# A change to a kernel

A Trainium2 kernel in raw Bass. Each change is traced through the code before it is run; then its result is given, and at the end why.

## The inputs

From the reference program:

~~~python
kernel_name = 'mk_xattn_ffn_d1_seqx_r8_7d4d0a'
~~~

The reference program's inputs, by name, type and shape:

~~~text
x: float32 [32, 128, 128]
ctx_1024: float32 [32, 128, 128]
L0_xattn_W_qkv: float32 [128, 3072]
L0_xattn_W_out: float32 [1024, 128]
L0_xattn_b_out: float32 [128]
L0_ffn_Wg: float32 [16, 128]
L0_ffn_bg: float32 [16]
L0_ffn_Wgu: float32 [16, 128, 256]
L0_ffn_bgu: float32 [16, 256]
L0_ffn_Wd: float32 [16, 128, 128]
L0_ffn_bd: float32 [16, 128]
~~~

## The kernel

This version passes the check below. Parts that the changes do not touch are left out, as marked.

~~~python
from contextlib import ExitStack
import concourse.bass as bass
from concourse import mybir
F32 = mybir.dt.float32
F16 = mybir.dt.float16
I32 = mybir.dt.int32
U32 = mybir.dt.uint32
ALU = mybir.AluOpType
ACT = mybir.ActivationFunctionType
AX = mybir.AxisListType
P = 128
HI, LO = 0, 1
# ... lines 13 to 18 left out
def xattn_moe_kernel(nc, x, ctx, W_qkv, W_out, b_out, Wg, bg, Wgu, bgu, Wd, bd, out):
    NB, S, D = x.shape
    INNER = W_out.shape[0]
    NE = Wg.shape[0]
    DH = 64
    NH = INNER // DH
    PAIRS = NB // 2
# ... lines 26 to 29 left out
    ROOM = TOK + P
    ROW = P + 2
    BLOCKS = 2 * TOK // P + NE
    BPAIRS = BLOCKS // 2
    NBUF = 12
# ... lines 35 to 37 left out
    places = nc.dram_tensor("places", [NE * ROOM + P, ROW], F32, kind="Internal").ap()
# ... lines 39 to 42 left out
    with es:
        def sb(name, shape, dt=F32):
            return es.enter_context(nc.sbuf_tensor(name, shape, dt))
        def sem(name):
            return es.enter_context(nc.semaphore(name))
        banks = [es.enter_context(nc.psum_tensor(f"bank{i}", [P, 512], F32)) for i in range(8)]
        score_bank = banks[0:2]
        pt_bank, o_bank, qk_bank, misc_bank, ot_bank, out_bank = banks[2:8]
# ... lines 51 to 57 left out
        w_qkv = sb("w_qkv", [P, 2, 3 * INNER], F16)
# ... lines 59 to 82 left out
        ones16 = sb("ones16", [P, P], F16)
# ... lines 84 to 86 left out
        row_no = sb("row_no", [P, NB, 2], I32)
# ... lines 88 to 98 left out
        zeros = sb("zeros", [P, 512])
        qkf = sb("qkf", [P, 2, 512])
# ... lines 101 to 112 left out
        rstd2 = sb("rstd2", [P, 2])
        y = sb("y", [P, 2, D])
        yT = sb("yT", [P, 256])
# ... lines 116 to 122 stand in the diff
        picked = sb("picked", [P, 4, NE])
        slots = sb("slots", [P, 2, 4], U32)
        denom = sb("denom", [P, 2])
        payload = sb("payload", [P, 2, 2, 2, ROW])
# ... lines 127 to 135 left out
        blocks_i = sb("blocks_i", [P, NE], I32)
# ... lines 137 to 140 left out
        expert_groups = sb("expert_groups", [1, GROUPS], I32)
        block_starts = sb("block_starts", [1, P // 2], I32)
        first_starts = sb("first_starts", [1, P // 2])
        ends = sb("ends", [1, NE], I32)
        names = """carrier in_small in_wo in_wd in_wgu
# ... lines 146 to 156 stand in the diff
        s = {n: sem("s_" + n) for n in names}
        block_in = [sem(f"s_block_in{i}") for i in range(NBUF)]
        scattered = [sem(f"s_scattered{i}") for i in range(2)]
# ... lines 160 to 164 left out
        def wait(eng, name, value):
            if not isinstance(value, int) or value > 0:
                eng.wait_ge(s[name], value)
        def wait_alone(eng, name, value):
            wait(eng, name, value)
            if not isinstance(value, int):
                eng.sem_inc(s["carrier"], 1)
        def live(p, r, lag):
            return not isinstance(p, int) or 0 <= p * STEPS + r - lag < ALLQ
        def pair_live(q):
            return not isinstance(q, int) or 0 <= q < PAIRS
        USES = {"YT": -2, "LG": -2, "V0": 1, "V1": 1, "RANK": -2, "PREP": 2, "V2": 1, "V3": 1}
        ORDER = list(USES)
        SPREADS = {(0, "LG"): (2, 1), (0, "RANK"): (3, 2), (PAIRS - 2, "PREP"): (5, 2)}
        def misc_before(p, item):
            if not isinstance(p, int):
                return p * len(ORDER) + (misc_before(2, item) - 2 * len(ORDER))
            before = [(pp, it) for pp in range(p) for it in ORDER]
# ... lines 183 to 189 stand in the diff
        def over_pairs(eng, body):
            for p in range(PAIRS + 2):
                body(p, p % 2)
        STAGES = 5
        def block_live(q, lag):
            return not isinstance(q, int) or 0 <= q - lag < BPAIRS
# ... lines 196 to 210 left out
        gu_bank, ht_bank, d_bank, table_bank = banks[2:4], banks[4:6], banks[6:8], banks[7]
# ... lines 212 to 283 left out
        def _(act):
# ... lines 285 to 291 left out
            def scale_ctx(q):
                wait(act, "prep_mm", q)
                nc.scalar.activation(xhat[:, 1, :, :], ctx_sb[:, bass.ds(q * 2, 2), :], ACT.Copy,
                                     scale=scale_to[:, 1:2]).then_inc(s["ctx_ok"], 1)
            def normal_rows(q):
                wait(act, "prep_mm", q)
                wait(act, "shift_ok", q - 1)
                for j in range(2):
                    nc.scalar.activation(xhat[:, 0, j, :], x_sb[:, q * 2 + j, :], ACT.Identity, bias=shift[:, j:j + 1],
                                         scale=rstd[:, j:j + 1]).then_inc(s["xhat_ok"], 1)
            act.wait_ge(s["scales"], 1)
            scale_ctx(0)
            for c in range(3):
                third = slice(c * INNER, (c + 1) * INNER)
                nc.scalar.activation(w_qkv[:, HI, third], stage[:, third], ACT.Copy, scale=scale_to[:, 0:1]).then_inc(s["w_hi"], 1)
                if c == 0:
                    act.wait_ge(s["prep_mm"], 1)
                    nc.scalar.activation(xT[:, 0, HI, :], misc_bank[:, :], ACT.Copy).then_inc(s["prep_hi"], 1)
# ... lines 310 to 320 stand in the diff
                nc.scalar.activation(v[:, par, HI, k // 2, 8 * (k % 2):8 * (k % 2) + 8, 0:DH],
                                     bank[:, :].rearrange("p (h d) -> p h d", h=8), ACT.Copy).then_inc(s["v_hi"], 1)
            for t in range(8):
                act.wait_ge(s["qk_mm"], t + 1)
                nc.scalar.activation(qk_item(0, t, HI).rearrange("p i n -> p (i n)"), first_bank[t % 2][:, :],
                                     ACT.Copy).then_inc(s["first_high"], 1)
                if t >= 4:
                    v_high(0, 0, t - 4, first_v_bank[t % 2])
                if t == 5:
                    act.wait_ge(s["prep_mm"], 2)
                    nc.scalar.activation(xT[:, 1, HI, :], ot_bank[:, :], ACT.Copy).then_inc(s["prep_hi"], 1)
# ... lines 332 to 335 left out
            def weights_high(p, r):
                if (p, r) == (0, 2):
                    act.wait_ge(s["scales"], 2)
                    nc.scalar.activation(w_out[:, HI].rearrange("p b n -> p (b n)"), stage[:, 3 * INNER:4096], ACT.Copy,
                                         scale=scale_to[:, 2:3]).then_inc(s["wo_hi"], 1)
                if (p, r) == (0, 6):
                    act.wait_ge(s["scales2"], 1)
                    act.wait_ge(s["in_wd"], 16)
                    nc.scalar.activation(w_d[:, HI, :, :].rearrange("p e n -> p (e n)"), stage[:, 0:NE * D], ACT.Copy,
                                         scale=scale_to[:, 3:4]).then_inc(s["d_hi"], 1)
                k = gu_chunk(p, r)
                if k is not None:
                    act.wait_ge(s["scales2"], 2)
                    e4, half = slice(4 * (k % 4), 4 * (k % 4) + 4), k // 4
                    nc.scalar.activation(w_gu[:, HI, e4, half * P:(half + 1) * P], gu_stage[:, half, e4], ACT.Copy,
                                         scale=scale_to[:, 5:6]).then_inc(s["gu_hi"], 1)
            def steps(p, par):
                for r in range(STEPS):
                    n = p * STEPS + r
                    if live(p, r, 6):
                        wait(act, "ot_mm", n - 5)
                        wait(act, "out_mm", n - 7)
                        nc.scalar.activation(oT[:, r % 2, HI, :], ot_bank[:, 0:256], ACT.Copy).then_inc(s["ot_hi"], 1)
                    if live(p, r, 1):
                        b = (r + 1) % 2
                        wait(act, "qmax_ok", n)
                        nc.scalar.activation(nbias[:, b, :], qmax[:, b, :], ACT.Copy, scale=bias_scale).then_inc(s["nbias_ok"], 1)
                        wait(act, "nbias_ok", n)
                        wait(act, "pt_mm", n - 2)
                        for k in range(4):
# ... lines 366 to 374 stand in the diff
                        nc.scalar.activation(pT[:, r % 2, HI, :], pt_bank[:, :], ACT.Copy).then_inc(s["pt_hi"], 1)
                    if pair_live(p + 1):
# ... lines 377 to 385 stand in the diff
                        nc.scalar.activation(xT[:, par, HI, :], misc_bank[:, :], ACT.Copy).then_inc(s["prep_hi"], 1)
                    if ORDER[r] == "YT" and pair_live(p - 2):
                        wait(act, "yT_mm", p - 1)
                        nc.scalar.activation(yT[:, :], misc_bank[:, 0:256], ACT.Copy).then_inc(s["misc_free"], 1)
                    if isinstance(p, int):
# ... lines 391 to 395 left out
            def expert_steps(q, u, i):
                if block_live(q, 5):
                    wait(act, "d_mm", q - 4)
                    wait_sent(act, q, u, i, 5 + NZ)
                    for t in range(2):
                        nc.scalar.activation(z[:, (u - 5) % NZ, t, :], d_bank[(u + 1) % 2][:, t * P:(t + 1) * P], ACT.Copy,
                                             scale=rows_in[:, (u + NBUF - 5) % NBUF, t, P:P + 1]).then_inc(s["z_ok"], 1)
                if block_live(q, 0):
                    wait(act, "t_mm", q + 1)
                    wait(act, "gu_mm", q - 1)
                    nc.scalar.activation(bT[:, u % 2].rearrange("p a b c -> p (a b c)"), t_bank[u % 2][:, 0:512],
                                         ACT.Copy).then_inc(s["t_ok"], 1)
                if block_live(q, 3):
                    wait(act, "ht_mm", q - 2)
                    wait(act, "d_mm", q - 4)
                    nc.scalar.activation(hT[:, (u + 1) % 2, HI, :], ht_bank[(u + 1) % 2][:, 0:256], ACT.Copy).then_inc(s["ht_hi"], 1)
# ... lines 412 to 421 left out
        def _(pool):
# ... lines 423 to 435 left out
            nc.gpsimd.memset(v[:, :, LO, :, :, DH:VW], 0.0).then_inc(s["ones_v"], 1)
            def inverse_root(ready, count, mean_var, ve, rs, done, adds):
                wait_alone(pool, ready, count)
                nc.gpsimd.tensor_scalar(ve[:, :], mean_var[:, :, 1], EPS, None, ALU.add).then_inc(s["pool_add"], 1)
                wait(pool, "pool_add", adds)
                nc.gpsimd.tensor_tensor(rs[:, :], ve[:, :], minus_half[:, :], ALU.pow).then_inc(s[done], 1)
            def row_shift(q):
                nc.gpsimd.tensor_tensor(under[:, :], zeros[:, 0:2], mv[:, :, 0], ALU.subtract).then_inc(s["under_ok"], 1)
                wait(pool, "rstd_ok", q + 1)
                wait(pool, "under_ok", q - 1)
                nc.gpsimd.tensor_tensor(shift[:, :], under[:, :], rstd[:, :], ALU.mult).then_inc(s["shift_ok"], 1)
            def add_b_out(q):
                wait(pool, "xhat_ok", q * 2 + 2)
                for j in range(2):
                    nc.gpsimd.tensor_tensor(x_sb[:, q * 2 + j, :], x_sb[:, q * 2 + j, :], bout_bc[:, :],
                                            ALU.add).then_inc(s["x_bias"], 1)
# ... lines 452 to 455 left out
            nc.gpsimd.iota(row_no[:, :, :], pattern=[[P, NB], [TOK, 2]], base=0, channel_multiplier=1).then_inc(s["consts"], 1)
            nc.gpsimd.iota(part_no[:, :], pattern=[[0, 1]], base=0, channel_multiplier=1,
                           allow_small_or_imprecise_dtypes=True).then_inc(s["consts"], 1)
            nc.gpsimd.memset(blank[:, 0:P + 1], 0.0).then_inc(s["blank_ok"], 1)
# ... lines 460 to 481 stand in the diff
                return p * 2 + (adds_before(2) - 4)
# ... lines 483 to 489 stand in the diff
                        inverse_root("stat_agg", p * 2 + 6, mv, var_eps, rstd, "rstd_ok", adds)
                        row_shift(p + 2)
                    if r == 4 and pair_live(p + 2):
                        add_b_out(p + 2)
                    if r == 6 and pair_live(p - 1):
                        adds = adds + 1
                        inverse_root("stat2_agg", p * 2, mv2, var_eps2, rstd2, "rstd2_ok", adds)
                    if r == 7 and pair_live(p - 1):
                        for j in range(2):
# ... lines 499 to 516 stand in the diff
            def send(q, u, i):
                if block_live(q, 5):
                    for t in range(2):
                        wait_alone(pool, "z_ok", q * 2 - 9 + t)
                        to = rows_in[:, (u + NBUF - 5) % NBUF, t, P + 1:ROW].bitcast(U32)
                        nc.gpsimd.indirect_dma_start(
                            out=results, out_offset=bass.IndirectOffsetOnAxis(ap=to, axis=0),
                            in_=z[:, (u - 5) % NZ, t, :], in_offset=None,
# ... lines 525 to 527 left out
        def _(dve):
# ... lines 529 to 568 left out
                nc.vector.tensor_tensor(xT[:, par, LO, :], bank[:, :], xT[:, par, HI, :], ALU.subtract).then_inc(s["misc_free"], 1)
            def v_low(q, par, k, bank=misc_bank):
                wait(dve, "v_hi", q * 4 + k + 1)
                heads = slice(8 * (k % 2), 8 * (k % 2) + 8)
                nc.vector.tensor_tensor(v[:, par, LO, k // 2, heads, 0:DH], bank[:, :].rearrange("p (h d) -> p h d", h=8),
                                        v[:, par, HI, k // 2, heads, 0:DH], ALU.subtract).then_inc(s["misc_free"], 1)
# ... lines 575 to 591 left out
            def qkv_low(c):
                third = slice(c * INNER, (c + 1) * INNER)
                dve.wait_ge(s["w_hi"], c + 1)
                nc.vector.scalar_tensor_tensor(out=w_qkv[:, LO, third], in0=stage[:, third], scalar=scale_to[:, 0:1],
                                               in1=w_qkv[:, HI, third], op0=ALU.mult, op1=ALU.subtract).then_inc(s["w_lo"], 1)
# ... lines 597 to 603 stand in the diff
            first_low(0)
            qkv_low(2)
            first_low(1)
# ... lines 607 to 610 left out
            link(nc.vector.tensor_tensor(fac[:, 1:2], scale_from[:, 0:1], scale_from[:, 1:2], ALU.mult))
            for t in range(4, 8):
                first_low(t)
                if t == 4:
                    link(nc.vector.tensor_tensor(fac[:, 4:5], fac[:, 1:2], scale_from[:, 0:1], ALU.mult))
                    link(nc.vector.tensor_scalar(fac[:, 0:1], fac[:, 4:5], DH ** -0.5, None, ALU.mult))
                    nc.vector.tensor_scalar(fac[:, 2:3], fac[:, 4:5], -DH ** -0.5, None, ALU.mult).then_inc(s["factors"], 1)
# ... lines 618 to 620 left out
            def largest_of(p, item):
                first, n = SPREADS[p, item]
                row_maxima(misc_bank, n)
                nc.vector.tensor_reduce(top[:, first:first + 1], misc_bank[:, P:P + n], AX.X, ALU.max).then_inc(s["misc_free"], 1)
                dve.wait_ge(s["misc_free"], misc_before(p, item) + 1)
# ... lines 626 to 639 left out
            def weights_low(p, r):
# ... lines 641 to 676 left out
                if k is not None:
                    e4, half = slice(4 * (k % 4), 4 * (k % 4) + 4), k // 4
                    dve.wait_ge(s["gu_hi"], k + 1)
                    nc.vector.scalar_tensor_tensor(out=w_gu[:, LO, e4, half * P:(half + 1) * P], in0=gu_stage[:, half, e4],
                                                   scalar=scale_to[:, 5:6], in1=w_gu[:, HI, e4, half * P:(half + 1) * P],
                                                   op0=ALU.mult, op1=ALU.subtract).then_inc(s["gu_lo"], 1)
            def steps(p, par):
                for r in range(STEPS):
                    n = p * STEPS + r
                    if live(p, r, 6):
                        wait(dve, "ot_hi", n - 5)
                        nc.vector.tensor_tensor(oT[:, r % 2, LO, :], ot_bank[:, 0:256], oT[:, r % 2, HI, :],
                                                ALU.subtract).then_inc(s["ot_lo"], 1)
                    if live(p, r, 0):
                        wait(dve, "score_mm", n + 1)
                        nc.vector.tensor_reduce(qmax[:, r % 2, :], score_bank[r % 2][:, :].rearrange("p (h k) -> p h k", h=4),
                                                AX.X, ALU.max).then_inc(s["qmax_ok"], 1)
                    if r in (2, 6) and pair_live(p - 1):
                        j = r // 4
                        wait(dve, "out_mm", p * 8 - 4 + 4 * j)
                        wait(dve, "x_bias", p * 2)
                        row = x_sb[:, p * 2 - 2 + j, :]
                        nc.vector.scalar_tensor_tensor(out=row, in0=out_bank[:, 0:P], scalar=fac[:, 3:4], in1=row,
                                                       op0=ALU.mult, op1=ALU.add).then_inc(s["x1_ok"], 1)
                    if r == 2 and pair_live(p - 2):
                        wait_alone(dve, "misc_free", misc_before(p, "V0"))
                        for j in range(2):
                            nc.vector.max(best[:, j, :], logits[:, j, :]).then_inc(s["best_ok"], 1)
                    if r == 6 and pair_live(p - 1):
                        for j in range(2):
                            wait_alone(dve, "x1_ok", p * 2 - 1 + j)
                            nc.vector.bn_stats(stats2[:, j, :], x_sb[:, p * 2 - 2 + j, :]).then_inc(s["stat2"], 1)
                    if live(p, r, 2):
                        wait(dve, "pt_hi", n - 1)
                        nc.vector.tensor_tensor(pT[:, r % 2, LO, :], pt_bank[:, :], pT[:, r % 2, HI, :],
                                                ALU.subtract).then_inc(s["pt_lo"], 1)
# ... lines 713 to 718 stand in the diff
                        if isinstance(p, int) and p == 0:
                            dve.wait_ge(in_x[1], 16)
                        prep_stats(p + 2)
                    if r == 2 and pair_live(p - 2):
                        for j in range(2):
# ... lines 724 to 739 stand in the diff
                            nc.vector.bn_aggr(mv2[:, j, :], stats2[:, j, :]).then_inc(s["stat2_agg"], 1)
                    if r == 7 and pair_live(p - 1):
                        wait(dve, "rstd2_ok", p)
                        wait(dve, "yT_mm", p - 1)
                        wait(dve, "ylow", p * 2 - 2)
                        for j in range(2):
                            nc.vector.tensor_scalar(y[:, j, :], x_sb[:, p * 2 - 2 + j, :], mv2[:, j, 0:1], rstd2[:, j:j + 1],
                                                    ALU.subtract, ALU.mult).then_inc(s["y_ok"], 1)
                    if live(p, r, 3):
                        wait(dve, "rsum_ok", n - 2)
                        wait(dve, "ot_mm", n - 6)
                        nc.vector.tensor_tensor(o_nat[:, (r - 3) % 4, :].rearrange("p (h d) -> p h d", h=4),
                                                o_bank[:, 0:4 * (DH + 1)].rearrange("p (h w) -> p h w", h=4)[:, :, 0:DH],
                                                rsum[:, :].unsqueeze(2).to_broadcast([P, 4, DH]), ALU.mult).then_inc(s["o_ok"], 1)
                    if ORDER[r] == "RANK" and pair_live(p - 2):
                        wait(dve, "rank_mm", p - 1)
                        now = next_place[:, par, :]
                        nc.vector.tensor_tensor(place_all, misc_bank[:, 0:2 * NE].rearrange("p (j e) -> p j e", j=2),
                                                now.unsqueeze(1).to_broadcast([P, 2, NE]), ALU.add).then_inc(s["place_ok"], 1)
                        nc.vector.tensor_tensor(next_place[:, 1 - par, :], misc_bank[:, 2 * NE:3 * NE], now, ALU.add).then_inc(s["next_ok"], 1)
                        wait(dve, "place_ok", p - 1)
                        nc.vector.tensor_tensor(picked[:, :, :].rearrange("p (j k) e -> p j k e", j=2),
                                                onehot[:, :, :].rearrange("p (j k) e -> p j k e", j=2),
                                                place_all.unsqueeze(2).to_broadcast([P, 2, 2, NE]), ALU.mult).then_inc(s["misc_free"], 1)
                    if r == 3 and pair_live(p - 2):
                        wait(dve, "onehot_ok", p - 1)
                        with nc.allow_low_precision(reason="ones and zeros, exact"):
                            nc.vector.tensor_reduce(chosen16[:, :, :], onehot[:, :, :].rearrange("p (j k) e -> p j e k", j=2),
                                                    AX.X, ALU.add).then_inc(s["chosen_ok"], 1)
                    if r == 5 and pair_live(p - 2):
# ... lines 770 to 785 stand in the diff
                        wait(dve, "lg_mm", p - 1)
                        nc.vector.tensor_tensor(logits[:, :, :], misc_bank[:, 0:2 * NE].rearrange("p (j e) -> p j e", j=2),
                                                bg_bc[:, :].unsqueeze(1).to_broadcast([P, 2, NE]), ALU.add).then_inc(s["misc_free"], 1)
                    if isinstance(p, int):
                        weights_low(p, r)
            over_pairs(dve, steps)
            final = next_place[:, PAIRS % 2, :]
            dve.wait_ge(s["misc_free"], misc_before(PAIRS + 2, "V0"))
            counts, blocks, upto, passed, mine, first = (blocks_f[:, k, :] for k in range(6))
            nc.vector.tensor_copy(ends[:, :], final[0:1, :]).then_inc(s["ends_ok"], 1)
            link(nc.vector.scalar_tensor_tensor(out=counts, in0=expert_no[:, :], scalar=-float(ROOM), in1=final, op0=ALU.mult, op1=ALU.add))
# ... lines 797 to 824 left out
            def expert_steps(q, u, i):
# ... lines 826 to 833 left out
                if block_live(q, 1):
# ... lines 835 to 837 left out
                    bank = gu_bank[b][:, :].rearrange("p (t c f) -> p t c f", t=2, c=2)
                    nc.vector.tensor_scalar(gate[:, b], bank[:, :, 0, :], scale_from[:, 5:6], LIMIT, ALU.mult, ALU.min).then_inc(s["gate_ok"], 1)
                    nc.vector.tensor_scalar(up[:, b], bank[:, :, 1, :], scale_from[:, 5:6], 1.0 + LIMIT, ALU.mult, ALU.min).then_inc(s["up_ok"], 1)
                if block_live(q, 3):
                    wait(dve, "ht_hi", q - 2)
                    nc.vector.tensor_tensor(hT[:, (u + 1) % 2, LO, :], ht_bank[(u + 1) % 2][:, 0:256], hT[:, (u + 1) % 2, HI, :],
                                            ALU.subtract).then_inc(s["ht_lo"], 1)
            over_blocks(dve, expert_steps)
            for g in range(NB // 4):
                dve.wait_ge(results_in[g % 4], 32 * (g // 4 + 1))
                nc.vector.tensor_tensor(r_in[:, g % 4, 0], r_in[:, g % 4, 0], r_in[:, g % 4, 1], ALU.add).then_inc(s["sum_ok"], 1)
                dve.wait_ge(s["sum_ok"], g + 1)
                rows = x_sb[:, 4 * g:4 * g + 4, :]
                nc.vector.scalar_tensor_tensor(out=rows, in0=r_in[:, g % 4, 0], scalar=scale_from[:, 3:4], in1=rows,
                                               op0=ALU.mult, op1=ALU.add).then_inc(s["fin_ok"], 1)
        @block.tensor
        def _(pe):
# ... lines 855 to 858 left out
            def prep(q, bank=misc_bank):
                wait(pe, "xhat_ok", q * 2 + 2)
                wait(pe, "ctx_ok", q + 1)
                for w in range(2):
                    for j in range(2):
                        last = nc.tensor.transpose(bank[:, (2 * w + j) * P:(2 * w + j + 1) * P], xhat[:, w, j, :], ident[:, :])
                last.then_inc(s["prep_mm"], 1)
# ... lines 866 to 877 stand in the diff
                                 xT[:, par, HI, src], xT[:, par, LO, src])
                last.then_inc(s["qk_mm"], 1)
            def project_v(par, k, bank=misc_bank):
                tok = slice(256 + (k // 2) * P, 256 + (k // 2) * P + P)
                cols = slice(2 * INNER + (k % 2) * 512, 2 * INNER + (k % 2) * 512 + 512)
                three(bank[:, :], xT[:, par, HI, tok], xT[:, par, LO, tok], w_qkv[:, HI, cols], w_qkv[:, LO, cols]
                      ).then_inc(s["v_mm"], 1)
            spreads = [0]
            def spread(bank, first, n):
                spreads[0] += 1
                pe.wait_ge(s["absmax"], first + n)
                nc.tensor.transpose(bank[0:n, 0:P], largest[:, first:first + n], ident[:, :]).then_inc(s["largest_mm"], 1)
                pe.wait_ge(s["diag_ok"], spreads[0])
                nc.tensor.matmul(bank[:, P:P + n], ones2[0:n, :], diag[0:n, 0:n], start=True, stop=True).then_inc(s["spread_mm"], 1)
# ... lines 892 to 896 left out
            wait(pe, "misc_free", 1)
            for t in range(8):
                pe.wait_ge(s["w_lo"], min(t // 2 + 1, 3))
                project_qk(0, 0, t, first_bank[t % 2])
                if t >= 4:
                    wait(pe, "misc_free", max(t - 4, 1))
# ... lines 903 to 906 left out
            def scores(par, r, n):
                j, half, odd = r // 4, (r // 2) % 2, r % 2
                rows, tok = slice(64 * odd, 64 * odd + 64), slice(j * P, j * P + P)
                wait(pe, "exp_ok", n - 1)
                for k in range(4):
                    a = [qk[rows, par, 0, h, 4 * half + k, tok] for h in range(2)]
                    b = [qk[rows, par, 1, h, 4 * half + k, tok] for h in range(2)]
                    last = three(score_bank[r % 2][:, k * P:(k + 1) * P], a[HI], a[LO], b[HI], b[LO])
                last.then_inc(s["score_mm"], 1)
            def steps(p, par):
                for r in range(STEPS):
                    if isinstance(p, int) and (p, r) == (1, 0):
                        pe.wait_ge(s["wgT_ok"], 1)
# ... lines 920 to 926 stand in the diff
                        wait(pe, "pt_lo", n - 2)
                        for k in range(4):
                            last = nc.tensor.transpose(pt_bank[:, k * P:(k + 1) * P], probs[:, r % 2, k, :], ident[:, :])
                        last.then_inc(s["pt_mm"], 1)
                    if pair_live(p + 1):
                        project_qk(p + 1, 1 - par, r)
                    item = ORDER[r]
                    if isinstance(p, int) and (p, item) in SPREADS:
                        wait(pe, "misc_free", misc_before(p, item))
                        spread(misc_bank, *SPREADS[p, item])
                    elif pair_live(p + USES[item]):
                        wait(pe, "misc_free", misc_before(p, item))
# ... lines 939 to 942 left out
                        elif item == "RANK":
                            wait(pe, "chosen_ok", p - 1)
# ... lines 945 to 960 left out
                    if live(p, r, 3):
# ... lines 962 to 966 left out
                        if r == 3 and isinstance(p, int) and p < 2:
                            wait(pe, "misc_free", 6 if p == 0 else misc_before(0, "V3") + 1)
# ... lines 969 to 979 left out
                    if live(p, r, 6):
                        wait(pe, "ot_lo", n - 5)
                        if isinstance(p, int) and (p, r) == (0, 6):
# ... lines 983 to 985 left out
                        for k in range(2):
                            blk = 2 * ((r - 6) % 4) + k
                            last = three(out_bank[:, 0:P], oT[:, r % 2, HI, k * P:(k + 1) * P], oT[:, r % 2, LO, k * P:(k + 1) * P],
                                         w_out[:, HI, blk, :], w_out[:, LO, blk, :], start=(blk == 0), stop=(blk == 7))
                        last.then_inc(s["out_mm"], 1)
            over_pairs(pe, steps)
            pe.wait_ge(s["table_cols"], 1)
# ... lines 993 to 998 stand in the diff
            def plus_bias(dst, a_hi, a_lo, b_hi, b_lo, bias):
                nc.tensor.matmul(dst, ones16[0:2, :], bias, start=True, stop=False)
                return three(dst, a_hi, a_lo, b_hi, b_lo, start=False)
            known = {}
            def load_experts(v, i):
                g = (v + 1) // 3
                if g not in known:
                    six = pe.value_load(expert_groups[0:1, bass.ds(i * (NBUF // 3) + g, 1)], min_val=0, max_val=NE ** 6 - 1)
# ... lines 1007 to 1010 left out
            def expert_steps(q, u, i):
# ... lines 1012 to 1015 left out
                if block_live(q, 0):
                    pe.wait_ge(block_in[u], i * 32 + 32)
                    wait(pe, "t_ok", q - 1)
                    for t in range(2):
                        for h in range(2):
# ... lines 1021 to 1030 stand in the diff
                    last.then_inc(s["gu_mm"], 1)
                if block_live(q, 0) and u + 1 < NBUF:
                    load_experts(u, i)
                if block_live(q, 4):
                    load_experts(u - 4, i)
                if block_live(q, 3):
                    wait(pe, "h_ok", q - 2)
                    wait(pe, "ht_lo", q - 4)
                    for t in range(2):
                        last = nc.tensor.transpose(ht_bank[(u + 1) % 2][:, t * P:(t + 1) * P], hidden[:, (u + 1) % 2, t, :], ident[:, :])
                    last.then_inc(s["ht_mm"], 1)
                if block_live(q, 4):
# ... lines 1043 to 1048 stand in the diff
                    last.then_inc(s["d_mm"], 1)
            over_blocks(pe, expert_steps)
_INS = ["x", "ctx_1024", "L0_xattn_W_qkv", "L0_xattn_W_out", "L0_xattn_b_out", "L0_ffn_Wg", "L0_ffn_bg",
# ... lines 1052 to 1068 left out
~~~

## The check

Each version is built for the chip and then run in the instruction-level simulator with its race detector on. The run must end, and the outputs must be finite and agree with the reference within bounds. A version can fail by a data race, a semaphore race, a deadlock, NaN or inf, wrong values, a read of memory that it has not written, or a refusal by the build. The simulator fills memory that was never written with NaN and refuses most reads of bytes that still belong to an earlier tile.

## Change 1, to the kernel above

~~~diff
--- before.py
+++ after.py
@@ -116,7 +116,6 @@
         logits = sb("logits", [P, 2, NE])
         best = sb("best", [P, 2, 8])
         best_at = sb("best_at", [P, 2, 8], U32)
-        gap = sb("gap", [P, 2])
         egap = sb("egap", [P, 2])
         onehot = sb("onehot", [P, 4, NE])
         chosen16 = sb("chosen16", [P, 2, NE], F16)
@@ -146,11 +145,11 @@
         zeroed consts ones_v blank_ok blank_in part_max absmax largest_mm row_max_ok diag_ok spread_mm scales scales2
         w_hi w_lo wo_hi wo_lo d_hi d_lo gu_hi gu_lo bias_half bias_out bias_in wgT_mm wgT_ok setup
         factors stat stat_agg pool_add rstd_ok under_ok shift_ok xhat_ok ctx_ok x_bias prep_mm prep_hi
-        qk_mm qk_copied first_high qk_high act_high qk_split v_mm v_hi misc_free
+        qk_mm qk_copied first_high first_split qk_high act_high act_split qk_split v_mm v_hi misc_free
         score_mm qmax_ok nbias_ok exp_ok pt_mm pt_hi pt_lo pv_mm rsum_ok o_ok ot_mm ot_hi ot_lo out_mm
         x1_ok stat2 stat2_agg rstd2_ok y_ok yhalf ylow yT_mm lg_mm rank_mm
-        best_ok best_at_ok gap_ok choice_ok onehot_ok chosen_ok egap_ok
-        place_ok next_ok slots_ok denom_ok wgt_ok row_ok
+        best_ok best_at_ok choice_ok onehot_ok chosen_ok egap_ok
+        place_ok next_ok slots_ok denom_ok wgt_ok wgt2_ok row_ok
         table_cols table_mm table_ok ends_ok cleared pool_cleared
         t_mm t_ok gu_mm gate_ok up_ok sig_ok glu_ok h_ok ht_mm ht_hi ht_lo d_mm z_ok
         sum_ok fin_ok fin_sent""".split()
@@ -183,7 +182,12 @@
             before += [(p, it) for it in ORDER[:ORDER.index(item)]]
             return 6 + sum(0 <= pp + USES[it] < PAIRS or (pp, it) in SPREADS for pp, it in before)
         FIRST, LAST = 2, PAIRS - 2
-        ACT_HIGH = (0, 4)
+        DIRECT = (1, 4)
+        VIA = [t for t in range(8) if t not in DIRECT]
+        def copied_before(q, t):
+            return (q - 1) * len(VIA) + sum(k < t for k in VIA)
+        def direct_before(q, t):
+            return (q - 1) * len(DIRECT) + sum(k < t for k in DIRECT)
         def qk_item(par, t, half):
             which, blk = (t % 4) // 2, 4 * (t // 4) + 2 * (t % 2)
             return qk[:, par, which, half, blk:blk + 2, :]
@@ -310,11 +314,14 @@
                     scale_ctx(1)
             def copy_qk(q, par, t):
                 wait(act, "qk_mm", q * 8 + t + 1)
-                wait(act, "qk_split", q * 8 + t - 1)
-                if t in ACT_HIGH:
+                if t in DIRECT:
+                    wait(act, "score_mm", q * 8 - 8)
                     nc.scalar.activation(qk_item(par, t, HI).rearrange("p i n -> p (i n)"), qk_bank[:, :],
                                          ACT.Copy).then_inc(s["act_high"], 1)
-                nc.scalar.activation(qkf[:, t % 2, :], qk_bank[:, :], ACT.Copy).then_inc(s["qk_copied"], 1)
+                else:
+                    k = copied_before(q, t)
+                    wait(act, "qk_split", k - 1)
+                    nc.scalar.activation(qkf[:, k % 2, :], qk_bank[:, :], ACT.Copy).then_inc(s["qk_copied"], 1)
             def v_high(q, par, k, bank=misc_bank):
                 wait(act, "v_mm", q * 4 + k + 1)
                 wait(act, "pv_mm", q * 8 - 12 + 4 * (k // 2))
@@ -366,9 +373,11 @@
                             last = nc.scalar.activation(probs[:, b, k, :], score_bank[b][:, k * P:(k + 1) * P],
                                                         ACT.Exp, bias=nbias[:, b, k:k + 1], scale=exp_scale)
                         last.then_inc(s["exp_ok"], 1)
-                    if r == 4 and pair_live(p - 2):
-                        wait(act, "gap_ok", p - 1)
-                        nc.scalar.activation(egap[:, :], gap[:, :], ACT.Exp).then_inc(s["egap_ok"], 1)
+                    if r == (4 if p == PAIRS + 1 else 5) and pair_live(p - 2):
+                        wait(act, "best_ok", p * 2 - 2)
+                        for j in range(2):
+                            nc.scalar.activation(egap[:, j:j + 1], best[:, j, 0:1], ACT.Exp, bias=best[:, j, 1:2],
+                                                 scale=-1.0).then_inc(s["egap_ok"], 1)
                     if live(p, r, 2):
                         wait(act, "pt_mm", n - 1)
                         wait(act, "pv_mm", n - 3)
@@ -377,9 +386,9 @@
                         copy_qk(p + 1, 1 - par, r)
                     if ORDER[r][0] == "V" and pair_live(p + 1):
                         v_high(p + 1, 1 - par, int(ORDER[r][1]))
-                    if r == 2 and pair_live(p + 2):
+                    if r == 1 and pair_live(p + 2):
                         scale_ctx(p + 2)
-                    if r == 3 and pair_live(p + 2):
+                    if r == 4 and pair_live(p + 2):
                         normal_rows(p + 2)
                     if ORDER[r] == "PREP" and pair_live(p + 2):
                         wait(act, "prep_mm", p + 3)
@@ -460,22 +469,38 @@
             nc.gpsimd.memset(blank[:, P + 1:ROW].bitcast(I32), NOWHERE).then_inc(s["blank_ok"], 1)
             inverse_root("stat_agg", 2, mv, var_eps, rstd, "rstd_ok", 1)
             def split_qk(q, par, t):
-                src = qkf[:, t % 2, :].rearrange("p (i n) -> p i n", i=2)
-                wait(pool, "qk_copied", q * 8 + t - 7)
-                if t in ACT_HIGH:
-                    wait(pool, "act_high", q * len(ACT_HIGH) + (ACT_HIGH.index(t) + 1 - len(ACT_HIGH)))
-                else:
-                    of_pool = [k for k in range(8) if k not in ACT_HIGH]
-                    if t == 0:
-                        wait(pool, "score_mm", q * 8 - 8)
-                    nc.gpsimd.tensor_tensor(qk_item(par, t, HI), src, zeros[:, :].rearrange("p (i n) -> p i n", i=2),
-                                            ALU.add).then_inc(s["qk_high"], 1)
-                    wait(pool, "qk_high", q * len(of_pool) + (of_pool.index(t) + 1 - len(of_pool)))
-                nc.gpsimd.tensor_tensor(qk_item(par, t, LO), src, qk_item(par, t, HI), ALU.subtract).then_inc(s["qk_split"], 1)
+                k = copied_before(q, t)
+                each = qkf[:, k % 2, :].rearrange("p (i n) -> p i n", i=2)
+                wait(pool, "qk_copied", k + 1)
+                if t == 0:
+                    wait(pool, "score_mm", q * 8 - 8)
+                nc.gpsimd.tensor_tensor(qk_item(par, t, HI), each, zeros[:, :].rearrange("p (i n) -> p i n", i=2),
+                                        ALU.add).then_inc(s["qk_high"], 1)
+                wait(pool, "qk_high", k + 1)
+                nc.gpsimd.tensor_tensor(qk_item(par, t, LO), each, qk_item(par, t, HI), ALU.subtract).then_inc(s["qk_split"], 1)
             inverse_root("stat_agg", 4, mv, var_eps, rstd, "rstd_ok", 2)
             pool.wait_ge(s["in_small"], 16 * 5)
             add_b_out(0)
             add_b_out(1)
+            def denominators(q):
+                wait(pool, "egap_ok", q * 2 + 2)
+                nc.gpsimd.tensor_scalar(denom[:, :], egap[:, :], 1.0, None, ALU.add).then_inc(s["denom_ok"], 1)
+            def finish_rows(q):
+                wait(pool, "wgt_ok", q + 1)
+                nc.gpsimd.tensor_tensor(payload[:, q % 2, :, 1, P], payload[:, q % 2, :, 0, P], egap[:, :],
+                                        ALU.mult).then_inc(s["wgt2_ok"], 1)
+                nc.gpsimd.tensor_copy(payload[:, q % 2, :, :, P + 1].bitcast(I32),
+                                      row_no[:, q * 2:q * 2 + 2, :]).then_inc(s["row_ok"], 1)
+            def scatter(q, rows):
+                wait(pool, "slots_ok", q + 1)
+                wait(pool, "wgt2_ok", q + 1)
+                wait(pool, "row_ok", q + 1)
+                wait_alone(pool, "ylow", q * 2 + 2)
+                for j in rows:
+                    for c in range(2):
+                        nc.gpsimd.indirect_dma_start(
+                            out=places, out_offset=bass.IndirectOffsetOnAxis(ap=slots[:, q % 2, 2 * j + c:2 * j + c + 1], axis=0),
+                            in_=payload[:, q % 2, j, c, :], in_offset=None).then_inc(scattered[q % 2], 16)
             def adds_before(p):
                 if isinstance(p, int):
                     return 2 + sum((pp + 2 < PAIRS) + (0 <= pp - 1 < PAIRS) for pp in range(p))
@@ -483,7 +508,7 @@
             def steps(p, par):
                 adds = adds_before(p)
                 for r in range(STEPS):
-                    if pair_live(p + 1):
+                    if pair_live(p + 1) and r in VIA:
                         split_qk(p + 1, 1 - par, r)
                     if r == 0 and pair_live(p + 2):
                         adds = adds + 1
@@ -499,18 +524,16 @@
                             wait(pool, "yhalf", p * 2 - 1 + j)
                             nc.gpsimd.tensor_tensor(halves[:, 1 - par, j, :, P:2 * P], y[:, j, :].unsqueeze(1).to_broadcast([P, 2, P]),
                                                     halves[:, 1 - par, j, :, 0:P], ALU.subtract).then_inc(s["ylow"], 1)
-                    if r == 6 and pair_live(p - 2):
-                        nc.gpsimd.tensor_copy(payload[:, par, :, :, P + 1].bitcast(I32),
-                                              row_no[:, p * 2 - 4:p * 2 - 2, :]).then_inc(s["row_ok"], 1)
-                        wait(pool, "slots_ok", p - 1)
-                        wait(pool, "wgt_ok", p * 2 - 2)
-                        wait(pool, "row_ok", p - 1)
-                        wait_alone(pool, "ylow", p * 2 - 2)
-                        for j in range(2):
-                            for c in range(2):
-                                nc.gpsimd.indirect_dma_start(
-                                    out=places, out_offset=bass.IndirectOffsetOnAxis(ap=slots[:, par, 2 * j + c:2 * j + c + 1], axis=0),
-                                    in_=payload[:, par, j, c, :], in_offset=None).then_inc(scattered[par], 16)
+                    if r == (5 if p == PAIRS + 1 else 6) and pair_live(p - 2):
+                        denominators(p - 2)
+                    if r == 6 and p - 2 in (PAIRS - 2, PAIRS - 1):
+                        finish_rows(p - 2)
+                        scatter(p - 2, (0, 1))
+                    if p <= PAIRS and pair_live(p - 3):
+                        if r == 0:
+                            finish_rows(p - 3)
+                        if r in (1, 4):
+                            scatter(p - 3, (r // 4,))
             over_pairs(pool, steps)
             pool.wait_ge(s["ends_ok"], 1)
             clear_ends(pool, range(13, NE), "pool_cleared")
@@ -597,7 +620,7 @@
             def first_low(t):
                 dve.wait_ge(s["first_high"], t + 1)
                 nc.vector.tensor_tensor(qk_item(0, t, LO), first_bank[t % 2][:, :].rearrange("p (i n) -> p i n", i=2),
-                                        qk_item(0, t, HI), ALU.subtract).then_inc(s["qk_split"], 1)
+                                        qk_item(0, t, HI), ALU.subtract).then_inc(s["first_split"], 1)
             qkv_low(0)
             prep_low(0, 0)
             qkv_low(1)
@@ -713,6 +736,10 @@
                     if live(p, r, 3):
                         wait(dve, "pv_mm", n - 2)
                         nc.vector.reciprocal(rsum[:, :], o_bank[:, 0:4 * (DH + 1)].rearrange("p (h w) -> p h w", h=4)[:, :, DH]).then_inc(s["rsum_ok"], 1)
+                    if pair_live(p + 1) and r in DIRECT:
+                        wait(dve, "act_high", direct_before(p + 1, r) + 1)
+                        nc.vector.tensor_tensor(qk_item(1 - par, r, LO), qk_bank[:, :].rearrange("p (i n) -> p i n", i=2),
+                                                qk_item(1 - par, r, HI), ALU.subtract).then_inc(s["act_split"], 1)
                     if ORDER[r][0] == "V" and pair_live(p + 1):
                         v_low(p + 1, 1 - par, int(ORDER[r][1]))
                     if r == 0 and pair_live(p + 2):
@@ -724,16 +751,12 @@
                             wait_alone(dve, "best_ok", p * 2 - 3 + j)
                             nc.vector.max_index(best_at[:, j, :], best[:, j, :], logits[:, j, :]).then_inc(s["best_at_ok"], 1)
                     if r == 3 and pair_live(p - 2):
-                        nc.vector.tensor_tensor(gap[:, :], best[:, :, 1], best[:, :, 0], ALU.subtract).then_inc(s["gap_ok"], 1)
                         wait(dve, "best_at_ok", p * 2 - 2)
                         wait(dve, "misc_free", misc_before(p, "RANK"))
                         nc.vector.tensor_copy(choice[:, :].rearrange("p (j k) -> p j k", j=2), best_at[:, :, 0:2]).then_inc(s["choice_ok"], 1)
                         wait(dve, "choice_ok", p - 1)
                         nc.vector.tensor_tensor(onehot[:, :, :], expert_no[:, :].unsqueeze(1).to_broadcast([P, 4, NE]),
                                                 choice[:, :].unsqueeze(2).to_broadcast([P, 4, NE]), ALU.is_equal).then_inc(s["onehot_ok"], 1)
-                    if r == 5 and pair_live(p - 2):
-                        wait(dve, "egap_ok", p - 1)
-                        nc.vector.tensor_scalar(denom[:, :], egap[:, :], 1.0, None, ALU.add).then_inc(s["denom_ok"], 1)
                     if r == 6 and pair_live(p - 1):
                         for j in range(2):
                             wait_alone(dve, "stat2", p * 2 - 1 + j)
@@ -770,16 +793,15 @@
                         wait(dve, "misc_free", misc_before(p, "RANK") + 1)
                         with nc.allow_low_precision(reason="one whole number and zeros, exact"):
                             nc.vector.tensor_reduce(slots[:, par, :], picked[:, :, :], AX.X, ALU.add).then_inc(s["slots_ok"], 1)
-                        wait(dve, "denom_ok", p - 1)
-                        nc.vector.reciprocal(payload[:, par, :, 0, P], denom[:, :]).then_inc(s["wgt_ok"], 1)
-                        wait(dve, "wgt_ok", p * 2 - 3)
-                        nc.vector.tensor_tensor(payload[:, par, :, 1, P], payload[:, par, :, 0, P], egap[:, :], ALU.mult).then_inc(s["wgt_ok"], 1)
                     if r == 7 and pair_live(p - 1):
                         if not isinstance(p, int) or p > 2:
                             dve.wait_ge(scattered[1 - par], (p - 2 + par) * 32)
                         for j in range(2):
                             wait(dve, "y_ok", p * 2 - 1 + j)
                             nc.vector.tensor_copy(halves[:, 1 - par, j, :, 0:P], y[:, j, :].unsqueeze(1).to_broadcast([P, 2, P])).then_inc(s["yhalf"], 1)
+                    if r == (5 if p == PAIRS + 1 else 7) and pair_live(p - 2):
+                        wait(dve, "denom_ok", p - 1)
+                        nc.vector.reciprocal(payload[:, par, :, 0, P], denom[:, :]).then_inc(s["wgt_ok"], 1)
                     if ORDER[r] == "PREP" and pair_live(p + 2):
                         prep_low(p + 2, par)
                     if ORDER[r] == "LG" and pair_live(p - 2):
@@ -866,12 +888,14 @@
             def project_qk(q, par, t, bank=qk_bank):
                 which, blk = (t % 4) // 2, 4 * (t // 4) + 2 * (t % 2)
                 src = slice(which * 256, which * 256 + 256)
-                if isinstance(q, int) and q == 0:
-                    wait(pe, "qk_split", t - 1)
-                elif isinstance(q, int) and q == 1 and t == 0:
-                    wait(pe, "qk_split", 8)
+                if q == 0:
+                    wait(pe, "first_split", t - 1)
+                elif q == 1 and t == 0:
+                    wait(pe, "first_split", 8)
+                elif (t - 1) % 8 in DIRECT:
+                    wait(pe, "act_split", direct_before(q, t))
                 else:
-                    wait(pe, "qk_copied", q * 8 + t - 8)
+                    wait(pe, "qk_copied", copied_before(q, t))
                 for i in range(2):
                     col = which * INNER + (blk + i) * P
                     last = three(bank[:, i * 256:i * 256 + 256], w_qkv[:, HI, col:col + P], w_qkv[:, LO, col:col + P],
@@ -920,7 +944,11 @@
                     n = p * STEPS + r
                     if live(p, r, 0):
                         if r in (0, 2):
-                            wait(pe, "qk_split", p * 8 + 4 + 2 * r)
+                            if p == 0:
+                                wait(pe, "first_split", 4 + 2 * r)
+                            else:
+                                wait(pe, "qk_split", copied_before(p, 4 + 2 * r))
+                                wait(pe, "act_split", direct_before(p, 4 + 2 * r))
                         scores(par, r, n)
                     if live(p, r, 2):
                         wait(pe, "exp_ok", n - 1)
@@ -993,6 +1021,10 @@
             for c in range(2):
                 last = nc.tensor.matmul(table_bank[0:1, c * P:(c + 1) * P], table_f[:, c:c + 1], ident[:, :], start=True, stop=True)
             last.then_inc(s["table_mm"], 1)
+            def fill(bank, n):
+                for k in range(n):
+                    nc.tensor.matmul(bank[:, :], ones16[:, :], w_qkv[:, HI, 0:512], start=True, stop=True)
+            fill(banks[2], 52)
             pe.wait_ge(s["table_ok"], 2)
             pe.wait_ge(s["gu_lo"], 8)
             pe.wait_ge(s["bias_in"], 16 * 4)
@@ -1021,10 +1053,13 @@
                             at = (2 * t + h) * P
                             last = nc.tensor.transpose(t_bank[u % 2][:, at:at + P], rows16[:, u, t, h * P:(h + 1) * P], ident16[:, :])
                     last.then_inc(s["t_mm"], 1)
+                    if isinstance(q, int) and q < 4:
+                        fill(ht_bank[0], (14, 2, 2, 2)[q])
                 if block_live(q, 1):
                     wait(pe, "t_ok", q)
                     wait(pe, "up_ok", q - 2)
                     b = (u + 1) % 2
+                    fill(gu_bank[b], 1)
                     for t, e in enumerate(experts_of(u - 1)):
                         last = plus_bias(gu_bank[b][:, t * 256:(t + 1) * 256], bT[:, b, t, HI, :], bT[:, b, t, LO, :],
                                          w_gu[:, HI, e, :], w_gu[:, LO, e, :], bias_gu[:, e, :])
@@ -1043,6 +1078,7 @@
                     wait(pe, "ht_lo", q - 3)
                     wait(pe, "z_ok", q * 2 - 10)
                     b = u % 2
+                    fill(d_bank[b], 1)
                     for t, e in enumerate(experts_of(u - 4)):
                         last = plus_bias(d_bank[b][:, t * P:(t + 1) * P], hT[:, b, HI, t * P:(t + 1) * P], hT[:, b, LO, t * P:(t + 1) * P],
                                          w_d[:, HI, e, :], w_d[:, LO, e, :], bias_d[:, e, :])
~~~

### Trace

1. The diff, hunk by hunk.
- `gap` goes. Semaphores `first_split`, `act_split`, `wgt2_ok` appear, and `gap_ok` goes.
- DIRECT=(1,4), VIA=(0,2,3,5,6,7), with counters `copied_before` and `direct_before`.
- ACT `copy_qk`: a DIRECT item goes straight to `qk` HI, the others go to `qkf[k%2]`.
- ACT `egap` is computed from `best`, at r 5 (r 4 in the last trip). `scale_ctx` moves to r 1, `normal_rows` to r 4.
- Pool: `split_qk` handles VIA only. New are `denominators`, `finish_rows` and `scatter`, mostly one pair later.
- DVE: `first_split`, a low half read from `qk_bank`, and the reciprocal at r 7 (r 5 last).
- PE: new waits in `project_qk` and before `scores`, and `fill` matmuls on banks[2], `ht_bank[0]`, `gu_bank[b]`, `d_bank[b]`.

2. Is `qk_bank` protected? For q=1, t=0 PE waits `first_split` 8. For t=1 it waits `qk_copied` 1. For t=2, (t-1) is DIRECT, so `act_split` 1. For t=5, `act_split` 2. For q=2, t=0, `qk_copied` 6. DVE reads the bank only after `act_high`, so the ACT and DVE reads do not collide, and `act_split` implies both are over.

3. Is `qkf` reused too early? k runs 0,1,2,... from q=1. ACT waits `qk_split` k-1 before writing slot k%2, so item k-2 is split. Pool waits `qk_copied` k+1, then `qk_high` k+1. The first pair no longer counts in `qk_split`, so the zero base agrees.

4. Does `scores` see all eight items? At p=1: r 0 waits `qk_split` 3 and `act_split` 1 (items 0,2,3 and 1); r 2 waits 6 and 2. At p=0: `first_split` 4 and 8. Overwriting a parity: both ACT DIRECT and Pool t=0 wait `score_mm` q*8-8, which is every score of pair q-2. Closed.

5. Operands. The new DVE subtract has one PSUM input, `qk_bank`, and one SBUF input. The `egap` activation takes a [P,1] bias `best[:, j, 1:2]` with scale -1.0, giving exp(second - first), the old value. Pool touches only SBUF. All are legal.

6. Moved ACT work. `scale_ctx(p+2)` waits `prep_mm` p+2, given by PE at (p-1,5). `normal_rows(p+2)` at r 4 waits `shift_ok` p+1, given by Pool at (p,0); Pool `add_b_out` at r 4 waits its `xhat_ok`. No cycle, and the next `row_shift` comes after that wait.

7. Can the last trips lock? Pool (PAIRS,6) issues `inverse_root`, `denominators(PAIRS-2)`, then `finish_rows`, which waits `wgt_ok` PAIRS-1 from DVE (PAIRS,7). DVE needs `rstd2_ok` and `denom_ok`, both issued earlier on Pool, and `scattered` for pair PAIRS-3, issued at Pool (PAIRS,1) and (PAIRS,4). It proceeds. At PAIRS+1 the order is ACT r 4, Pool r 5, DVE r 5, Pool r 6. Each pair is scattered once: pairs up to PAIRS-3 by the p-3 branch, the last two by the r 6 branch.

8. `payload` and `slots` reuse. At p=3, r 7 DVE waits `scattered[0]` 64, pair 0's four DMAs, issued at Pool (3,1) and (3,4). At p=4 it waits `scattered[1]` 64. The reciprocal for pair 2 at (4,7) and `slots` for pair 2 at (4,5) come later on DVE. `denom`: Pool's next write at (p,6) follows its own `wgt_ok` wait at (p,0). These close.

9. `egap` has one buffer. Who reads it last? Formerly DVE read it at r 5 and `gap_ok` from the next DVE step ordered the rewrite. Now Pool reads it in `finish_rows(p-3)` at (p,0), incrementing `wgt2_ok`. ACT rewrites it for pair p-2 at (p,5), waiting only on `best_ok` p*2-2. With p=3: Pool reads pair 0's `egap` at (3,0), ACT writes pair 1's at (3,5). Is there a chain from `wgt2_ok`'s instruction to ACT?
- `wgt2_ok` is waited for only in Pool's `scatter`.
- ACT's `qk_split` waits: at (3,3), k=20, value 19, meaning item t=0 split, which Pool issues at (3,0) before `finish_rows`. The split of t=2, issued after it, is required by value 20 at (3,5), but `copy_qk` stands after the `egap` block in the step.
- `shift_ok` p+1 in `normal_rows` at r 4: `row_shift` is issued before `finish_rows` at r 0.
- `best_ok` comes from DVE (3,2). DVE's last tie to Pool there is `denom_ok` and `ylow` from trip 2. `x_bias` 6 at (3,2) covers pairs 0 to 2, last added at Pool (0,4).
- PE: `y_ok` 4 for YT at (3,0) comes from DVE (2,7). Its `qk_split` waits at (3,0) and (3,2) are for pair 3's items, made in trip 2.
- `scattered` is waited for by DVE only at r 7.
None of the printed waits covers it.

10. Other trips. A middle p repeats this. At p=PAIRS `copy_qk` is not even live, and `finish_rows(PAIRS-3)` at (PAIRS,0) again has no chain to ACT r 5. At p=PAIRS+1 the read was at Pool (PAIRS,6); PE YT and ACT's `yT_mm` wait lead back only to DVE (PAIRS,7), whose waits on Pool all concern work issued before the read: no chain there either. The gap is thus in trips 3 to PAIRS+1. Per the Trainium skill's overview, engines have independent streams synchronised only by semaphores, so five steps of distance are no order.

11. PE fills. banks[2] was last read for `pt_lo`, which PE waited on. `ht_bank[0]` is banks[4], read last before `qk_split`/`act_split` waits, and the first real transposes into it come at q=3 after the fill. `gu_bank[b]` fill follows `up_ok` q-2, covering block q-3; `d_bank[b]` follows `z_ok` 2(q-5), covering block q-6. `plus_bias` restarts with start=True. The fill of `ones16` over 128 partitions rests on a left-out initialisation.

12. Weighing. The qk path, the tail and the fills hold. The write of `egap` by ACT against Pool's multiply in `finish_rows` is a write-after-read that no printed wait orders, first at p=3. Values would likely stay right in time, so the race detector is what should object. A detector that credits increments beyond the awaited value, or a left-out wait, is the remaining doubt. Forecast: a data race on `egap`.

Verdict before the run: it fails with a data race (chance of passing: 27 in 100).

### Result

The version failed with a data race.

~~~text
RaceCondition: Single-core race (core 0)
WRITE(egap) without proper synchronization with prior op READ(egap) which is Pool instruction #100, but this WRITE is only synchronized with Pool instructions through #99.
Prior Instruction I-4335 :  PL TensorTensor wait:S[s_wgt_ok]>=1 out=[dt.float32@payload_set+258:[[1040, 128], [260, 2]]] in=[dt.float32@payload_set+128:[[1040, 128], [260, 2]], dt.float32@egap_set:[[2, 128], [1, 2]]] op=AluOpType.mult  update:S[s_wgt2_ok]++1
Current Instruction I-1667 : ACT Activation wait:S[s_best_ok]>=4 out=[dt.float32@egap_set:[[2, 128], [1, 1]]] in=[dt.float32@best_set:[[16, 128], [1, 1]], dt.float32@best_set+1:[[16, 128], [1, 1]], -1, 0] func=ActivationFunctionType.Exp  update:S[s_egap_ok]++1
~~~

## Trying a fix

Step 9 found this fault: `s_wgt_ok` >= 1 marks the read as `finish_rows(0)`, Pool #100, and `s_best_ok` >= 4 marks the write as trip 3. ACT is synchronized only through #99, so it must wait for `wgt2_ok`, the read's own increment.

~~~diff
--- before.py
+++ after.py
@@ -376,4 +376,5 @@
                     if r == (4 if p == PAIRS + 1 else 5) and pair_live(p - 2):
                         wait(act, "best_ok", p * 2 - 2)
+                        wait(act, "wgt2_ok", p - 2)
                         for j in range(2):
                             nc.scalar.activation(egap[:, j:j + 1], best[:, j, 0:1], ACT.Exp, bias=best[:, j, 1:2],
~~~

Before pair p-2 is written, p-2 earlier multiplies have finished, and Pool's older `denom` reads with them. Trip 2 needs no wait. The awaited multiply is at Pool (p,0), or (PAIRS,6) for the last trip, and depends only on earlier ACT work, so no cycle appears. The next `wgt2_ok` increment follows through `egap_ok`, `denom_ok` and `wgt_ok`. The remaining risk is a second fault behind this one, in the moved scatters or the fills. Chance of passing: 85 in 100.

The patched version passed the check.

The passing run confirms that the `wgt2_ok` wait removes the race; the patched version was not run on a chip. It cures the fault and keeps the whole change. It gives up the freedom of ACT to write a pair's `egap` before Pool's multiply for the previous pair has finished. The "must" in the try is too strong: a wait for a later Pool increment, such as the `row_ok` of the same pair, would order the read as well, and a second `egap` buffer with a wait one pair further back is another way.

## Why change 1 failed

In the kernel before the change, DVE made the last read of `egap` and then issued `gap_ok`, which ACT awaited before the next write. The change moved that read to Pool and removed `gap_ok`.

The rule comes from the message and the Trainium skill's overview: engines are ordered only through semaphores, and unsynchronised access is a real hazard. A chip is therefore exposed: a late Pool would multiply by the next pair's value. How often that would happen was not run.

The trace in hindsight. The forecast was right, by the right cause. Step 9 decided it: it followed the printed waits from Pool to ACT and found none that covers the multiply. Its `qk_split` values of 19 and 20 recount correctly. One detail in it is wrong: the old `gap_ok` that ordered the rewrite came from DVE at r 3 of the next trip, not from the next step.

Step 9's `y_ok` 4 for YT and step 10's last trip rest on a PE wait that is left out, and step 11's `ones16` on a left-out initialisation.

The result settles step 12's two doubts: no hidden wait covered the multiply, and no credit beyond what was awaited hid the race. The patched version leaves the fills and the qk path unchanged, so neither fails the check.

The trace did not examine the reuse of `best`. The printed lines order it: ACT's read, `egap_ok`, Pool's `denominators`, `denom_ok`, then DVE's reciprocal ahead of its next write of `best`. The patched version passed with no wait added there.

To carry over. When a change moves a read to another engine or drops a semaphore, look for a chain of waits from that read to the next write of the same bytes, whatever the distance in loop steps. The chain may start at the read's own increment or at that of a later compute instruction on the same engine.
